# A change to a kernel

A Trainium2 kernel in raw Bass. Each change is traced through the code before it is run; then its result is given, and at the end why.

## The inputs

From the reference program:

~~~python
kernel_name = 'mk_vit_tower_d1_tok_img512_r4_0a3ec5'
~~~

The reference program's inputs, by name, type and shape:

~~~text
x: float32 [64, 3, 224, 224]
L0_tok_w: float32 [128, 768]
L0_tok_b: float32 [128]
L0_attn_Wq: float32 [512, 128]
L0_attn_Wkv: float32 [1024, 128]
L0_attn_Wo: float32 [128, 512]
L0_ffn_router_w: float32 [11, 128]
L0_ffn_W1: float32 [6, 128, 341]
L0_ffn_b1: float32 [6, 341]
L0_ffn_W2: float32 [6, 341, 128]
L0_ffn_b2: float32 [6, 128]
~~~

## The kernel

This version passes the check below. Parts that the changes do not touch are left out, as marked.

~~~python
import concourse.bass as bass
from concourse import mybir
from contextlib import ExitStack
P = 128
F32 = mybir.dt.float32
F32R = mybir.dt.float32r
U32 = mybir.dt.uint32
I32 = mybir.dt.int32
ALU = mybir.AluOpType
ACT = mybir.ActivationFunctionType
AX = mybir.AxisListType
IMAGES, CHANNELS, SIDE, PATCH = 64, 3, 224, 16
GRID = SIDE // PATCH
PLACES = GRID * GRID
D = 128
K_PATCH = CHANNELS * PATCH * PATCH
KT = K_PATCH // P
ROWS8 = P // PATCH
HEADS, DH = 8, 64
PAIRS = HEADS // 2
EXPERTS, FF, PARTS = 6, 341, 11
FT = -(-EXPERTS * FF // P)
FPAD = FT * P
FEW = EXPERTS // 2
FT_FEW = -(-FEW * FF // P)
EPS = 1e-5
MASKED = -1000000.0
TILES = PLACES * IMAGES // P
HALF_W = GRID // 2
CHUNKS = TILES // HALF_W
BODY = 2 * HALF_W
AHEAD = 3
PACK = AHEAD + 1
BEHIND = 2
START = BEHIND + 1
TURNS = (TILES - PACK - START) // BODY
HALVES = 2
IPAIRS = IMAGES // 2
PT = 2 * PLACES
HP = PLACES // 2
class Tile:
    def __init__(self, turn, k):
        self.turn, self.k = turn, k
    def plus(self, d):
        return Tile(self.turn, self.k + d)
    def count(self, per, extra):
        return self.turn * (per * BODY) + (per * self.k + extra)
    def looped(self):
        return not isinstance(self.turn, int)
    def real(self):
        return self.looped() or 0 <= self.k < TILES
def until(eng, sem, value):
    if not isinstance(value, int) or value > 0:
        eng.wait_ge(sem, value)
def steps(eng, step):
    for n in range(-PACK, START):
        step(Tile(0, n))
    with eng.Fori(0, TURNS) as turn:
        for n in range(START, START + BODY):
            step(Tile(turn, n))
    for n in range(START + TURNS * BODY, TILES + BEHIND):
        step(Tile(0, n))
class Pair:
    def __init__(self, turn, k):
        self.turn, self.k = turn, k
    def plus(self, d):
        return Pair(self.turn, self.k + d)
    def count(self, per, extra):
        return self.turn * (2 * per) + (per * self.k + extra)
    def number(self):
        return self.k if isinstance(self.turn, int) else None
    def first(self):
        return self.number() == 0
    def last(self):
        return self.number() == IPAIRS - 1
def pairs(eng, pair):
    for k in range(2):
        pair(Pair(0, k))
    with eng.Fori(0, (IPAIRS - 4) // 2) as turn:
        for k in range(2, 4):
            pair(Pair(turn, k))
    for k in range(IPAIRS - 2, IPAIRS):
        pair(Pair(0, k))
def build(nc, x, tok_w, tok_b, wq, wkv, wo, router_w, w1, b1, w2, b2, part_w, out):
    h1_dram = nc.dram_tensor("h1_dram", (IMAGES, PLACES, D), F32, kind="Internal").ap()
    ctx = ExitStack()
    with ctx:
        def sb(name, shape, dt=F32, at=ctx):
            return at.enter_context(nc.sbuf_tensor(name, shape, dt))
        def sem(name):
            return ctx.enter_context(nc.semaphore(name))
# ... lines 92 to 94 left out
        ident = sb("ident", [P, P])
# ... lines 96 to 101 left out
        eps = sb("eps", [P, 1])
        one = ExitStack()
# ... lines 104 to 118 left out
        h0 = sb("h0", [P, HALF_W, D], at=one)
        z = sb("z", [P, 2, D], at=one)
        zT = sb("zT", [P, HALF_W, P], at=one)
        zT_hi = sb("zT_hi", [P, 2, P], F32R, at=one)
        zT_lo = sb("zT_lo", [P, 2, P], F32R, at=one)
        kq = sb("kq", [P, HEADS, 2, P], at=one)
        vw = sb("vw", [P, 2, 2, PAIRS, D], at=one)
        sm = sb("sm", [P, 2, HEADS, IMAGES], at=one)
        pe_ = sb("pe_", [P, 2, HEADS, IMAGES], at=one)
        pT = sb("pT", [P, PAIRS, P], at=one)
        h1 = sb("h1", [P, 2, D], at=one)
        z2 = sb("z2", [P, 2, D], at=one)
        smax = sb("smax", [P, 2, HEADS], at=one)
        ssum = sb("ssum", [P, 2, HEADS], at=one)
        sinv = sb("sinv", [P, 2, HEADS], at=one)
        stats = sb("stats", [P, 2, 6], at=one)
        moments = sb("moments", [P, 2, 2], at=one)
        lnv = sb("lnv", [P, 2, 1], at=one)
        guess = sb("guess", [P, 2, 1], at=one)
        newt = sb("newt", [P, 2, 2], at=one)
        rstd = sb("rstd", [P, 2, 1], at=one)
        one.close()
        two = ExitStack()
        w1_hi = sb("w1_hi", [P, FPAD], F32R, at=two)
        w1_lo = sb("w1_lo", [P, FPAD], F32R, at=two)
        w2_hi = sb("w2_hi", [P, FT, D], F32R, at=two)
# ... lines 145 to 169 left out
        bank = [ctx.enter_context(nc.psum_tensor(f"bank{i}", [P, 512], F32)) for i in range(8)]
        xT_ps = bank[0:2]
        wide = bank[2:4]
        s_ps, t_ps, y_ps, h_ps = bank[4:8]
        tw_in, bias_in, attn_w_in, mlp_w_in = sem("tw_in"), sem("bias_in"), sem("attn_w_in"), sem("mlp_w_in")
        x_in = [sem("x_in0"), sem("x_in1")]
        consts, zeroed, prep_pe, prep_ev, prep_hi = \
            sem("consts"), sem("zeroed"), sem("prep_pe"), sem("prep_ev"), sem("prep_hi")
        packed = sem("packed")
        xT_ready, xT_done = sem("xT_ready"), sem("xT_done")
        proj_ready, h0_done = sem("proj_ready"), sem("h0_done")
        ln_vec = [sem("ln1_vec"), sem("ln2_vec")]
        ln_act = [sem("ln1_act"), sem("ln2_act")]
        z_ready, zT_ready, zT_done, zT_lo_done = \
            sem("z_ready"), sem("zT_ready"), sem("zT_done"), sem("zT_lo_done")
        kq_ready, kq_done = sem("kq_ready"), sem("kq_done")
        vw_ready, vw_done = sem("vw_ready"), sem("vw_done")
        s_ready, masked, max_done, shifted, exp_done, sum_done, inv_done, p_ready = \
            sem("s_ready"), sem("masked"), sem("max_done"), sem("shifted"), sem("exp_done"), \
            sem("sum_done"), sem("inv_done"), sem("p_ready")
        pT_ready, pT_done, pv_ready, h1_done = sem("pT_ready"), sem("pT_done"), sem("pv_ready"), sem("h1_done")
        h1_saved = [sem("h1_saved0"), sem("h1_saved1")]
        z2_ready, z2T_ready, z2T_done = sem("z2_ready"), sem("z2T_ready"), sem("z2T_done")
        route_vec, route_pe, route_act, route_pool = \
            sem("route_vec"), sem("route_pe"), sem("route_act"), sem("route_pool")
        w_hi_done, w_lo_done = sem("w_hi_done"), sem("w_lo_done")
        zp_hi_done, zp_ready = sem("zp_hi_done"), sem("zp_ready")
        up_ready, gelu_done, gw_hi_done, gw_ready, down_done = \
            sem("up_ready"), sem("gelu_done"), sem("gw_hi_done"), sem("gw_ready"), sem("down_done")
# ... lines 199 to 203 left out
        def load_x(eng, r, half):
            for a in range(2):
                src = x[:, :, bass.ds((2 * r + a) * PATCH, PATCH), half * HALF_W * PATCH:(half + 1) * HALF_W * PATCH]
                src = src.rearrange("b c y w -> b c y w")
                for c in range(CHANNELS):
                    eng.dma_start(xbuf[a * IMAGES:(a + 1) * IMAGES, half, c * PATCH:(c + 1) * PATCH, :],
                                  src[:, c, :, :]).then_inc(x_in[half], 16)
        X_DMAS = 2 * CHANNELS * 16
        def by_use(eng, mlp):
            used = eng.value_load(late_used[0:1, 0:1], min_val=0, max_val=1)
            with eng.If(used < 1):
                mlp(FT_FEW)
            with eng.Else():
                mlp(FT)
        @block.sync
        def _(sp):
            load_x(sp, 0, 0)
            load_x(sp, 0, 1)
            def save_h1(m):
                sp.wait_ge(h1_done, m.count(1, 1))
                r2 = m.k // GRID * 2
                w = m.k % GRID
                for a in range(2):
                    place = m.turn * (2 * GRID) + ((r2 + a) * GRID + w)
                    sp.dma_start(h1_dram[:, bass.ds(place, 1), :].rearrange("b o d -> b (o d)"),
                                 h1[a * IMAGES:(a + 1) * IMAGES, m.k % 2, :]).then_inc(h1_saved[m.k % 2], 16)
            def step(n):
                m = n.plus(AHEAD)
                if m.real() and m.k % HALF_W == HALF_W - 1 and (m.looped() or m.k + BODY < TILES):
                    sp.wait_ge(packed, m.count(1, 1))
                    load_x(sp, m.turn + (m.k // BODY + 1), m.k // HALF_W % 2)
                if n.plus(-1).real():
                    save_h1(n.plus(-1))
            steps(sp, step)
            for k in range(2):
                sp.wait_ge(h1_saved[k], 32 * TILES // 2)
            def load_h1(j):
                if j.number() not in (0, 1):
                    sp.wait_ge(o_done, j.count(1, -1))
                for b in range(2):
                    img = j.count(2, b)
                    sp.dma_start(h1_in[:, j.k % 2, 2 * b:2 * b + 2, :],
                                 h1_dram[bass.ds(img, 1), :, :].rearrange("o (p a) d -> (o p) a d", a=2)
                                 ).then_inc(h1_loaded[j.k % 2], 16)
            def save(j):
                sp.wait_ge(o_done, j.count(1, 1))
                for b in range(2):
                    img = j.count(2, b)
                    sp.dma_start(out[bass.ds(img, 1), :, :].rearrange("o (p a) d -> (o p) a d", a=2),
                                 o_sb[:, j.k % 2, 2 * b:2 * b + 2, :]).then_inc(o_saved[j.k % 2], 16)
            def pair(j):
                load_h1(j)
                if not j.first():
                    save(j.plus(-1))
                if j.last():
                    save(j)
# ... lines 260 to 263 left out
        def _(pool):
            pool.memset(ident[:, :], 0.0).then_inc(zeroed, 1)
            pool.memset(mask[:, :, :], 3.0e38).then_inc(zeroed, 1)
            pool.memset(eps[:, :], EPS).then_inc(consts, 1)
            pool.memset(b1_rows[:, :], 0.0).then_inc(zeroed, 1)
            pool.memset(w1_raw[:, EXPERTS * FF:FPAD], 0.0).then_inc(zeroed, 1)
# ... lines 270 to 279 left out
            def step(n):
                b = n.k % 2
                if n.real():
                    pool.wait_ge(max_done, n.count(1, 1))
                    pool.tensor_tensor(sm[:, b, :, :], sm[:, b, :, :],
                                       smax[:, b, :].unsqueeze(2).to_broadcast([P, HEADS, IMAGES]),
                                       ALU.subtract).then_inc(shifted, 1)
                if n.real():
                    pool.wait_ge(inv_done, n.count(1, 1))
                    pool.tensor_tensor(pe_[:, b, :, :], pe_[:, b, :, :],
                                       sinv[:, b, :].unsqueeze(2).to_broadcast([P, HEADS, IMAGES]),
                                       ALU.mult).then_inc(p_ready, 1)
            steps(pool, step)
            pool.wait_ge(z2T_done, TILES)
            for k in range(2):
                pool.wait_ge(h1_saved[k], 32 * TILES // 2)
            pool.memset(onehot[:, :], 1.0).then_inc(route_pool, 1)
            pool.iota(places[:, :], pattern=[[1, PARTS]], base=0, channel_multiplier=0,
# ... lines 298 to 308 left out
            def mlp(tiles):
                def weigh(j, t):
                    pool.wait_ge(gelu_done, j.count(tiles, t + 1))
                    if not (j.first() and t < 4):
                        pool.wait_ge(down_done, j.count(tiles, t - 3))
                    if t == 0:
                        pool.wait_ge(ewp_ready, j.count(1, 1))
                    pool.tensor_tensor(gw_hi[:, t % 4, :].rearrange("p (b s) -> p b s", b=2),
                                       g[:, t % 4, :].rearrange("p (b s) -> p b s", b=2),
                                       ewp[:, j.k % 2, t, :].unsqueeze(2).to_broadcast([P, 2, PLACES]),
                                       ALU.mult).then_inc(gw_hi_done, 1)
                def pair(j):
                    for t in range(tiles):
                        weigh(j, t)
# ... lines 323 to 326 left out
        def _(act):
            act.dma_start(tw_raw[:, :], tok_w).then_inc(tw_in, 16)
            act.dma_start(tok_bias[:, :], tok_b.partition_broadcast(P)).then_inc(bias_in, 16)
            for dst, src in ((wq_raw, wq), (wk_raw, wkv[0:HEADS * DH, :]), (wv_raw, wkv[HEADS * DH:2 * HEADS * DH, :])):
                act.dma_start(dst[:, :, :], src.rearrange("(t p) j -> p t j", p=P)).then_inc(attn_w_in, 16)
            act.dma_start(wo_raw[:, :], wo).then_inc(attn_w_in, 16)
            act.wait_ge(zeroed, 5)
# ... lines 334 to 347 left out
            for i in range(2):
                act.wait_ge(prep_pe, i + 1)
                act.activation(twT[:, 3 * i:3 * i + 3, :], bank[i][:, 0:3 * P].rearrange("p (k e) -> p k e", e=D),
                               ACT.Copy).then_inc(prep_ev, 1)
            for q in range(2):
                act.wait_ge(prep_pe, 4 + q)
                act.activation(qk_hi[:, q, :, :], bank[4 + q][:, :].rearrange("p (k e) -> p k e", e=D),
                               ACT.Copy, scale=DH ** -0.5).then_inc(prep_hi, 1)
            def log(m, which):
                act.wait_ge(ln_vec[which], m.count(5, 2))
                act.activation(lnv[:, which, :], moments[:, which, 1:2], ACT.Ln, bias=eps[:, 0:1]).then_inc(ln_act[which], 1)
            def exp(m, which):
                act.wait_ge(ln_act[which], m.count(2, 1))
                act.activation(guess[:, which, :], lnv[:, which, :], ACT.Exp, scale=-0.5).then_inc(ln_act[which], 1)
            def take_x(m, h):
                act.wait_ge(xT_ready, m.count(2, h + 1))
                until(act, proj_ready, m.count(1, 0))
                act.activation(xT[:, h, :, :], xT_ps[h][:, 0:3 * P].rearrange("p (k t) -> p k t", t=P),
                               ACT.Copy).then_inc(xT_done, 1)
            def take_vw(n, a):
                act.wait_ge(vw_ready, n.count(2, a + 1))
                if a == 0:
                    until(act, pv_ready, n.count(1, -1))
                act.activation(vw[:, n.k % 2, a, :, :], wide[a][:, :].rearrange("p (t f) -> p t f", f=D),
                               ACT.Copy).then_inc(vw_done, 1)
            def take_kq(m, i):
                act.wait_ge(kq_ready, m.count(2, i + 1))
                if i == 0:
                    until(act, s_ready, m.count(1, 0))
                act.activation(kq[:, 2 * i:2 * i + 2, :, :],
                               wide[i % 2][:, :].rearrange("p (h a t) -> p h a t", a=2, t=P),
                               ACT.Copy).then_inc(kq_done, 1)
            act.wait_ge(consts, 1)
            def step(n):
                emb, nrm, key, prev, last = n.plus(AHEAD), n.plus(2), n.plus(1), n.plus(-1), n.plus(-BEHIND)
                pair_due = n.k % 2 == 1 and key.real()
                if emb.real():
                    take_x(emb, 0)
                if last.real():
                    log(last, 1)
                if emb.real():
                    take_x(emb, 1)
                if last.real():
                    exp(last, 1)
                if n.real():
                    take_vw(n, 0)
                if nrm.real():
                    act.wait_ge(zT_ready, nrm.count(1, 1))
                    act.activation(zT_hi[:, nrm.k % 2, :], t_ps[:, 0:P], ACT.Copy)
                    act.activation(zT[:, nrm.k % HALF_W, :], t_ps[:, 0:P], ACT.Copy).then_inc(zT_done, 1)
                if n.real():
                    take_vw(n, 1)
                    act.wait_ge(shifted, n.count(1, 1))
                    until(act, pT_ready, n.count(1, -1))
                    act.activation(pe_[:, n.k % 2, :, :], sm[:, n.k % 2, :, :], ACT.Exp).then_inc(exp_done, 1)
                if prev.real():
                    act.wait_ge(pT_ready, prev.count(1, 1))
                    act.activation(pT[:, :, :], t_ps[:, :].rearrange("p (t q) -> p t q", q=P), ACT.Copy).then_inc(pT_done, 1)
                if pair_due:
                    take_kq(key, 0)
                if emb.real():
                    log(emb, 0)
                    exp(emb, 0)
                if pair_due:
                    for i in range(1, PAIRS):
                        take_kq(key, i)
                if last.real():
                    act.wait_ge(z2T_ready, last.count(1, 1))
                    w0 = last.turn * (2 * GRID) + (last.k // GRID * 2 * GRID + last.k % GRID)
                    for a in range(2):
                        act.activation(z2T[:, :, bass.ds(w0 + a * GRID, 1)].rearrange("p b o -> p (b o)"),
                                       h_ps[:, a * IMAGES:(a + 1) * IMAGES], ACT.Copy).then_inc(z2T_done, 1)
            steps(act, step)
            act.wait_ge(mlp_w_in, 8 * 16)
            act.wait_ge(p_ready, TILES)
            act.wait_ge(h1_saved[0], 32 * TILES // 2)
            act.wait_ge(h1_saved[1], 32 * TILES // 2)
            act.activation(w1_hi[:, :], w1_raw[:, :], ACT.Copy).then_inc(w_hi_done, 1)
            act.activation(w2_hi[:, :, :], w2_raw[:, :, :], ACT.Copy).then_inc(w_hi_done, 1)
            act.wait_ge(route_vec, 3)
            act.activation(gate[:, 1, 0:PARTS], gate[:, 0, 0:PARTS], ACT.Exp, bias=gate[:, 2, 8:9]).then_inc(route_act, 1)
            def mlp(tiles):
                def gelu(j, t):
                    act.wait_ge(up_ready, j.count(tiles, t + 1))
                    if not (j.first() and t < 4):
                        act.wait_ge(gw_ready, j.count(tiles, t - 3))
                    act.activation(g[:, t % 4, :], bank[t % 4][:, 0:PT], ACT.Gelu,
                                   bias=b1_col[:, t:t + 1]).then_inc(gelu_done, 1)
                def split_z(j):
                    until(act, up_ready, j.count(tiles, -tiles))
                    act.activation(zp_hi[:, j.k % 2, :],
                                   z2T[:, bass.ds(j.count(2, 0), 2), :].rearrange("p b t -> p (b t)"),
                                   ACT.Copy).then_inc(zp_hi_done, 1)
                def take_y(j):
                    act.wait_ge(down_done, j.count(tiles, tiles))
                    if not j.first():
                        act.wait_ge(o_ready, j.count(1, 0))
                    for b in range(2):
                        act.activation(yT[:, j.k % 2, b * PLACES:(b + 1) * PLACES],
                                       bank[4 + j.k % 2][:, b * PLACES:(b + 1) * PLACES], ACT.Identity,
                                       bias=b2p[:, j.k % 2, b:b + 1]).then_inc(yT_done, 1)
                def pair(j):
                    for t in range(tiles):
                        gelu(j, t)
                        if t == 1 and not j.last():
                            split_z(j.plus(1))
                        if t == 3 and not j.first():
                            take_y(j.plus(-1))
                    if j.last():
                        take_y(j)
                pairs(act, pair)
            act.activation(zp_hi[:, 0, :], z2T[:, 0:2, :].rearrange("p b t -> p (b t)"), ACT.Copy).then_inc(zp_hi_done, 1)
            act.wait_ge(route_vec, 19)
            act.wait_ge(late_known, 1)
            by_use(act, mlp)
        @block.tensor
        def _(pe):
            def mm3(o, a_hi, a_lo, b_hi, b_lo, start, stop):
                pe.matmul(o, a_hi, b_hi, start=start, stop=False)
                pe.matmul(o, a_lo, b_hi, start=False, stop=False)
                return pe.matmul(o, a_hi, b_lo, start=False, stop=stop)
# ... lines 469 to 490 left out
            pe.transpose(bank[3][:, 0:FT], b1_rows[:, :], ident[0:FT, 0:FT])
            pe.transpose(bank[3][:, 64:64 + PARTS], router_sb[:, :], ident[0:PARTS, 0:PARTS]).then_inc(prep_pe, 1)
            pe.wait_ge(prep_ev, 9)
            def turn_x(m, h):
                if h == 0:
                    pe.wait_ge(packed, m.count(1, 1))
                until(pe, xT_done, m.count(2, h - 1))
                for k in range(3):
                    row = (3 * h + k) * ROWS8
                    mm = pe.transpose(xT_ps[h][:, k * P:(k + 1) * P],
                                      patch[:, m.k % 2, row:row + ROWS8, :].rearrange("p r c -> p (r c)"), ident[:, :])
                mm.then_inc(xT_ready, 1)
            def project(m):
                pe.wait_ge(xT_done, m.count(2, 2))
                until(pe, z2T_done, m.count(2, -2 * 5))
                for k in range(KT):
                    h, kk = k // 3, k % 3
                    mm = pe.matmul(h_ps[:, 0:D], xT[:, h, kk, :], twT[:, k, :], start=(k == 0), stop=(k == KT - 1))
                mm.then_inc(proj_ready, 1)
            def turn_z(m):
                pe.wait_ge(z_ready, m.count(1, 1))
                until(pe, pT_done, m.count(1, -3))
                pe.transpose(t_ps[:, 0:P], z[:, m.k % 2, :], ident[:, :]).then_inc(zT_ready, 1)
            def keys(m, i):
                if i == 0:
                    pe.wait_ge(zT_lo_done, m.count(1, 2))
                if i < 2:
                    if m.looped() or m.k > 0:
                        pe.wait_ge(vw_done, m.count(2, i - 1))
                else:
                    pe.wait_ge(kq_done, m.count(2, i - 1))
                for q in range(2):
                    mm = mm3(wide[i % 2][:, q * 2 * P:(q + 1) * 2 * P], qk_hi[:, q, i, :], qk_lo[:, q, i, :],
                             zT_hi[:, :, :].rearrange("p a t -> p (a t)"), zT_lo[:, :, :].rearrange("p a t -> p (a t)"),
                             True, True)
                mm.then_inc(kq_ready, 1)
            def values(n, a):
                if n.k % 2 == 0:
                    pe.wait_ge(kq_done, n.count(2, a + 3))
                else:
                    pe.wait_ge(vw_done, n.count(2, a - 1))
                lhs = zT[:, n.k % HALF_W, a * IMAGES:(a + 1) * IMAGES]
                for q in range(2):
                    mm = pe.matmul(wide[a][q * IMAGES:(q + 1) * IMAGES, :], lhs, vo[:, q, :, :], start=True, stop=True)
                mm.then_inc(vw_ready, 1)
            def scores(n):
                pe.wait_ge(kq_done, n.count(2, 4 - n.k % 2 * 2))
                until(pe, masked, n.count(1, 0))
                for a in range(2):
                    t = slice(a * IMAGES, (a + 1) * IMAGES)
                    mm = pe.matmul(s_ps[t, :], zT[:, n.k % HALF_W, t], kq[:, :, n.k % 2, t], start=True, stop=True)
                mm.then_inc(s_ready, 1)
            def turn_p(m):
                pe.wait_ge(p_ready, m.count(1, 1))
                pe.wait_ge(zT_done, m.count(1, 4) if m.looped() else min(m.k + 4, TILES))
                for t in range(PAIRS):
                    mm = pe.transpose(t_ps[:, t * P:(t + 1) * P], pe_[:, m.k % 2, 2 * t:2 * t + 2, :].rearrange("p h k -> p (h k)"), ident[:, :])
                mm.then_inc(pT_ready, 1)
            def mix(m):
                pe.wait_ge(pT_done, m.count(1, 1))
                pe.wait_ge(vw_done, m.count(2, 2))
                until(pe, h1_done, m.count(1, 0))
                for t in range(PAIRS):
                    for a in range(2):
                        s = slice(a * IMAGES, (a + 1) * IMAGES)
                        mm = pe.matmul(y_ps[s, 0:D], pT[:, t, s], vw[:, m.k % 2, a, t, :],
                                       start=(t == 0), stop=(t == PAIRS - 1))
                mm.then_inc(pv_ready, 1)
            def turn_z2(m):
                pe.wait_ge(z2_ready, m.count(1, 1))
                h0_seen = m.count(1, 6) if m.looped() else min(m.k + 6, TILES)
                pe.wait_ge(h0_done, h0_seen)
                pe.transpose(h_ps[:, 0:P], z2[:, m.k % 2, :], ident[:, :]).then_inc(z2T_ready, 1)
            def step(n):
                emb, nrm, key, prev, last = n.plus(AHEAD), n.plus(2), n.plus(1), n.plus(-1), n.plus(-BEHIND)
                pair_due = n.k % 2 == 1 and key.real()
                if n.real():
                    scores(n)
                if emb.real():
                    turn_x(emb, 0)
                    turn_x(emb, 1)
                if n.real():
                    values(n, 0)
                if nrm.real():
                    turn_z(nrm)
                if n.real():
                    values(n, 1)
                if prev.real():
                    turn_p(prev)
                if emb.real():
                    project(emb)
                if pair_due:
                    keys(key, 0)
                    keys(key, 1)
                if prev.real():
                    mix(prev)
                if pair_due:
                    keys(key, 2)
                    keys(key, 3)
                if last.real():
                    turn_z2(last)
            steps(pe, step)
            pe.wait_ge(route_vec, 1)
            pe.wait_ge(z2T_done, 2 * TILES)
            pe.matmul(bank[6][0:IMAGES, 0:PARTS], zsum[:, :], routerT[:, :], start=True, stop=True).then_inc(route_pe, 1)
            pe.wait_ge(route_vec, 13)
            pe.transpose(bank[6][0:PARTS, 0:IMAGES], gate[:, 7, 0:PARTS], ident[0:IMAGES, 0:IMAGES]).then_inc(route_pe, 1)
            pe.wait_ge(route_vec, 14)
            pe.matmul(bank[6][0:EXPERTS, 0:IMAGES], part_sb[:, :], gateT[:, :], start=True, stop=True).then_inc(route_pe, 1)
# ... lines 600 to 609 left out
                def up(j, t):
                    if t == 0:
                        pe.wait_ge(zp_ready, j.count(1, 1))
                    if not (j.first() and t < 4):
                        pe.wait_ge(gelu_done, j.count(tiles, t - 3))
                    f = slice(t * P, (t + 1) * P)
                    mm3(bank[t % 4][:, 0:PT], w1_hi[:, f], w1_lo[:, f], zp_hi[:, j.k % 2, :], zp_lo[:, j.k % 2, :],
                        True, True).then_inc(up_ready, 1)
                def down(j, t):
                    pe.wait_ge(gw_ready, j.count(tiles, t + 1))
                    if t == 0 and j.number() not in (0, 1):
                        pe.wait_ge(yT_done, j.count(2, -2))
                    mm = mm3(bank[4 + j.k % 2][:, 0:PT], w2_hi[:, t, :], w2_lo[:, t, :], gw_hi[:, t % 4, :],
                             gw_lo[:, t % 4, :], t == 0, t == tiles - 1)
                    mm.then_inc(down_done, 1)
                    return mm
                def turn_y(j):
                    pe.wait_ge(yT_done, j.count(2, 2))
                    if not j.first():
                        pe.wait_ge(o_done, j.count(1, 0))
                    for b in range(2):
                        for a in range(2):
                            c = 2 * b + a
                            mm = pe.transpose(bank[6][0:HP, c * D:(c + 1) * D],
                                              yT[:, j.k % 2, b * PLACES + a:(b + 1) * PLACES:2], ident[:, :])
                    mm.then_inc(o_ready, 1)
# ... lines 636 to 638 left out
                def pair(j):
                    for t in range(tiles):
                        if t + lead < tiles:
                            up(j, t + lead)
                        elif not j.last():
                            up(j.plus(1), t + lead - tiles)
                        down(j, t)
                        if t == 5 and not j.first():
                            turn_y(j.plus(-1))
                    if j.last():
                        turn_y(j)
# ... lines 650 to 654 left out
        def _(dve):
            dve.wait_ge(prep_pe, 3)
            dve.tensor_copy(woT[:, :, :], bank[2][:, :].rearrange("p (t f) -> p t f", f=D)).then_inc(prep_ev, 1)
            for q in range(2):
                dve.wait_ge(prep_hi, 1 + q)
                dve.scalar_tensor_tensor(out=qk_lo[:, q, :, :], in0=bank[4 + q][:, :].rearrange("p (k e) -> p k e", e=D),
                                         scalar=DH ** -0.5, in1=qk_hi[:, q, :, :].bitcast(F32), op0=ALU.mult,
                                         op1=ALU.subtract).then_inc(prep_ev, 1)
            for q in range(2):
                dve.wait_ge(prep_pe, 6 + q)
                dve.tensor_copy(vo[:, q, :, :], bank[6 + q][:, :].rearrange("p (t f) -> p t f", f=D)).then_inc(prep_ev, 1)
            dve.wait_ge(prep_pe, 8)
            dve.tensor_copy(b1_col[:, :], bank[3][:, 0:FT]).then_inc(prep_ev, 1)
            dve.tensor_copy(routerT[:, :], bank[3][:, 64:64 + PARTS]).then_inc(prep_ev, 1)
            dve.wait_ge(bias_in, 16)
            dve.wait_ge(consts, 4)
            def stats_of(which, src):
                dve.bn_stats(stats[:, which, :], src).then_inc(ln_vec[which], 1)
            def moments_of(which):
                dve.bn_aggr(moments[:, which, :], stats[:, which, :]).then_inc(ln_vec[which], 1)
            def norm_apply(m, which, src, dst, done):
                y = guess[:, which, 0:1]
                dve.wait_ge(ln_act[which], m.count(2, 2))
                dve.tensor_scalar(newt[:, which, 0:1], moments[:, which, 1:2], EPS, y, ALU.add, ALU.mult).then_inc(ln_vec[which], 1)
                dve.wait_ge(ln_vec[which], m.count(5, 3))
                dve.tensor_scalar(newt[:, which, 1:2], newt[:, which, 0:1], y, -0.5, ALU.mult, ALU.mult).then_inc(ln_vec[which], 1)
                dve.wait_ge(ln_vec[which], m.count(5, 4))
                dve.tensor_scalar(rstd[:, which, :], newt[:, which, 1:2], 1.5, y, ALU.add, ALU.mult).then_inc(ln_vec[which], 1)
                dve.wait_ge(ln_vec[which], m.count(5, 5))
                dve.tensor_scalar(dst, src, moments[:, which, 0:1], rstd[:, which, 0:1], ALU.subtract, ALU.mult).then_inc(done, 1)
            def pack(m):
                c, w = m.k // HALF_W % 2, m.k % HALF_W
                if w == 0:
                    dve.wait_ge(x_in[c], m.turn * X_DMAS + X_DMAS * (m.k // BODY + 1))
                until(dve, xT_ready, m.count(2, -2))
                dve.tensor_copy(patch[:, m.k % 2, :, :], xbuf[:, c, :, w * PATCH:(w + 1) * PATCH]).then_inc(packed, 1)
            def step(n):
                emb, nrm, last = n.plus(AHEAD), n.plus(2), n.plus(-BEHIND)
                b = n.k % 2
                if last.real():
                    dve.wait_ge(pv_ready, last.count(1, 1))
                    k = last.k // 2
                    until(dve, h1_saved[last.k % 2], last.turn * (16 * BODY) + 32 * k)
                    dve.tensor_tensor(h1[:, last.k % 2, :], y_ps[:, 0:D], h0[:, last.k % HALF_W, :], ALU.add).then_inc(h1_done, 1)
                    dve.wait_ge(h1_done, last.count(1, 1))
                    stats_of(1, h1[:, last.k % 2, :])
                    until(dve, ln_vec[1], last.count(5, 1))
                if n.real():
                    dve.wait_ge(s_ready, n.count(1, 1))
                    until(dve, exp_done, n.count(1, -1))
                    dve.tensor_tensor(sm[:, b, :, :], s_ps[:, :].rearrange("p (h k) -> p h k", k=IMAGES),
                                      mask[:, :, :], ALU.min).then_inc(masked, 1)
                if last.real():
                    moments_of(1)
                if n.real():
                    dve.wait_ge(masked, n.count(1, 1))
                    dve.tensor_reduce(smax[:, b, :], sm[:, b, :, :], AX.X, ALU.max).then_inc(max_done, 1)
                if last.real():
                    norm_apply(last, 1, h1[:, last.k % 2, :], z2[:, last.k % 2, :], z2_ready)
                if nrm.real():
                    dve.wait_ge(zT_done, nrm.count(1, 1))
                    dve.tensor_tensor(zT_lo[:, nrm.k % 2, :], zT[:, nrm.k % HALF_W, :],
                                      zT_hi[:, nrm.k % 2, :].bitcast(F32), ALU.subtract).then_inc(zT_lo_done, 1)
                if n.real():
                    dve.wait_ge(exp_done, n.count(1, 1))
                    dve.tensor_reduce(ssum[:, b, :], pe_[:, b, :, :], AX.X, ALU.add).then_inc(sum_done, 1)
                if n.real():
                    dve.wait_ge(sum_done, n.count(1, 1))
                    dve.reciprocal(sinv[:, b, :], ssum[:, b, :]).then_inc(inv_done, 1)
                if emb.real():
                    dve.wait_ge(proj_ready, emb.count(1, 1))
                    dve.tensor_tensor(h0[:, emb.k % HALF_W, :], h_ps[:, 0:D], tok_bias[:, :], ALU.add).then_inc(h0_done, 1)
                    dve.wait_ge(h0_done, emb.count(1, 1))
                    stats_of(0, h0[:, emb.k % HALF_W, :])
                    dve.wait_ge(ln_vec[0], emb.count(5, 1))
                if n.plus(PACK).real():
                    pack(n.plus(PACK))
                if emb.real():
                    moments_of(0)
                    norm_apply(emb, 0, h0[:, emb.k % HALF_W, :], z[:, emb.k % 2, :], z_ready)
            steps(dve, step)
            rv = [0]
            def link(ins):
                rv[0] += 1
                ins.then_inc(route_vec, 1)
            dve.wait_ge(z2T_done, 2 * TILES)
            dve.wait_ge(p_ready, TILES)
            dve.wait_ge(h1_saved[0], 32 * TILES // 2)
            dve.wait_ge(h1_saved[1], 32 * TILES // 2)
            link(dve.tensor_reduce(zsum[:, :], z2T[:, :, :], AX.X, ALU.add))
            dve.wait_ge(w_hi_done, 1)
            dve.tensor_tensor(w1_lo[:, :], w1_raw[:, :], w1_hi[:, :].bitcast(F32), ALU.subtract).then_inc(w_lo_done, 1)
# ... lines 747 to 769 left out
            dve.tensor_scalar(gate[:, 6, 0:PARTS], places[:, :], gate[:, 2, 15:16], gate[:, 4, 1:2],
                              ALU.is_equal, ALU.mult).then_inc(w_lo_done, 1)
            dve.wait_ge(route_vec, 12)
            dve.wait_ge(w_lo_done, 3)
            dve.tensor_tensor(gate[:, 7, 0:PARTS], gate[:, 5, 0:PARTS], gate[:, 6, 0:PARTS], ALU.add).then_inc(w_lo_done, 1)
            dve.wait_ge(w_lo_done, 4)
            link(dve.tensor_scalar(gate[:, 7, 0:PARTS], gate[:, 7, 0:PARTS], gate[:, 2, 12:13], None, ALU.mult))
# ... lines 777 to 783 left out
            dve.wait_ge(route_pe, 4)
            dve.tensor_reduce(late_w[:, 0:1], bank[7][0:1, 0:IMAGES], AX.X, ALU.add).then_inc(late_vec, 1)
            dve.wait_ge(late_vec, 1)
            dve.tensor_scalar(late_used[:, :], late_w[:, 0:1], 0.0, None, ALU.is_gt).then_inc(late_known, 1)
# ... lines 788 to 793 left out
            def weights_of(j):
                img = j.count(2, 0)
                dve.tensor_copy(b2p[:, j.k % 2, :], b2w[:, bass.ds(img, 2)])
                dve.tensor_copy(ewp[:, j.k % 2, :, :], ew_unit[:, :, bass.ds(img, 2)]).then_inc(ewp_ready, 1)
            def split_z(j):
                b = j.k % 2
                src = z2T[:, bass.ds(j.count(2, 0), 2), :].rearrange("p b t -> p (b t)")
                dve.wait_ge(zp_hi_done, j.count(1, 1))
                dve.tensor_tensor(zp_lo[:, b, :], src, zp_hi[:, b, :].bitcast(F32), ALU.subtract).then_inc(zp_ready, 1)
            def add_h1(j):
                dve.wait_ge(o_ready, j.count(1, 1))
                k = j.k // 2
                dve.wait_ge(h1_loaded[j.k % 2], j.turn * 32 + 32 * (k + 1))
                until(dve, o_saved[j.k % 2], j.turn * 32 + 32 * k)
                dve.tensor_tensor(o_sb[:, j.k % 2, :, :], bank[6][0:HP, :].rearrange("p (c d) -> p c d", d=D),
                                  h1_in[:, j.k % 2, :, :], ALU.add).then_inc(o_done, 1)
            def mlp(tiles):
                def weigh(j, t):
# ... lines 812 to 823 left out
                def pair(j):
                    for t in range(tiles):
                        weigh(j, t)
                        if t == 2 and not j.last():
                            split_z(j.plus(1))
                        if t == 4 and not j.last():
                            weights_of(j.plus(1))
                        if t == 6 and not j.first():
                            add_h1(j.plus(-1))
                    if j.last():
                        add_h1(j)
# ... lines 835 to 838 left out
_INS = ['x', 'L0_tok_w', 'L0_tok_b', 'L0_attn_Wq', 'L0_attn_Wkv', 'L0_attn_Wo', 'L0_ffn_router_w', 'L0_ffn_W1',
        'L0_ffn_b1', 'L0_ffn_W2', 'L0_ffn_b2']
_PARTITIONS = [(6,), (5, 1), (4, 2), (4, 1, 1), (3, 3), (3, 2, 1), (3, 1, 1, 1), (2, 2, 2), (2, 2, 1, 1),
               (2, 1, 1, 1, 1), (1, 1, 1, 1, 1, 1)]
def kernel(**inputs):
# ... lines 844 to 849 left out
    for name in _INS:
        a = _np.ascontiguousarray(inputs[name])
        arrays[f"in_{name}"] = a
        args.append(nc.dram_tensor(f"in_{name}", a.shape, _mybir.dt.from_np(a.dtype), kind="ExternalInput").ap())
# ... lines 854 to 858 left out
    args.append(nc.dram_tensor("in_part_w", table.shape, F32, kind="ExternalInput").ap())
    out = nc.dram_tensor("out_0", (IMAGES, PLACES, D), F32, kind="ExternalOutput").ap()
# ... lines 861 to 864 left out
~~~

## The check

Each version is built for the chip and then run in the instruction-level simulator with its race detector on. The run must end, and the outputs must be finite and agree with the reference within bounds. A version can fail by a data race, a semaphore race, a deadlock, NaN or inf, wrong values, a read of memory that it has not written, or a refusal by the build. The simulator fills memory that was never written with NaN and refuses most reads of bytes that still belong to an earlier tile.

## Change 1, to the kernel above

~~~diff
--- before.py
+++ after.py
@@ -49,6 +49,9 @@
         return not isinstance(self.turn, int)
     def real(self):
         return self.looped() or 0 <= self.k < TILES
+def norms(n):
+    first, second = n.plus(AHEAD).real(), n.plus(-1).real()
+    return slice(0 if first else 1, 2 if second else 1)
 def until(eng, sem, value):
     if not isinstance(value, int) or value > 0:
         eng.wait_ge(sem, value)
@@ -135,7 +138,7 @@
         moments = sb("moments", [P, 2, 2], at=one)
         lnv = sb("lnv", [P, 2, 1], at=one)
         guess = sb("guess", [P, 2, 1], at=one)
-        newt = sb("newt", [P, 2, 2], at=one)
+        newt = sb("newt", [P, 2, 2, 1], at=one)
         rstd = sb("rstd", [P, 2, 1], at=one)
         one.close()
         two = ExitStack()
@@ -178,8 +181,9 @@
         packed = sem("packed")
         xT_ready, xT_done = sem("xT_ready"), sem("xT_done")
         proj_ready, h0_done = sem("proj_ready"), sem("h0_done")
-        ln_vec = [sem("ln1_vec"), sem("ln2_vec")]
-        ln_act = [sem("ln1_act"), sem("ln2_act")]
+        stats_done = [sem("stats1_done"), sem("stats2_done")]
+        moments_done, log_done, guess_done = sem("moments_done"), sem("log_done"), sem("guess_done")
+        newton = sem("newton")
         z_ready, zT_ready, zT_done, zT_lo_done = \
             sem("z_ready"), sem("zT_ready"), sem("zT_done"), sem("zT_lo_done")
         kq_ready, kq_done = sem("kq_ready"), sem("kq_done")
@@ -353,12 +357,12 @@
                 act.wait_ge(prep_pe, 4 + q)
                 act.activation(qk_hi[:, q, :, :], bank[4 + q][:, :].rearrange("p (k e) -> p k e", e=D),
                                ACT.Copy, scale=DH ** -0.5).then_inc(prep_hi, 1)
-            def log(m, which):
-                act.wait_ge(ln_vec[which], m.count(5, 2))
-                act.activation(lnv[:, which, :], moments[:, which, 1:2], ACT.Ln, bias=eps[:, 0:1]).then_inc(ln_act[which], 1)
-            def exp(m, which):
-                act.wait_ge(ln_act[which], m.count(2, 1))
-                act.activation(guess[:, which, :], lnv[:, which, :], ACT.Exp, scale=-0.5).then_inc(ln_act[which], 1)
+            def guess_rstd(n):
+                w = norms(n)
+                act.wait_ge(moments_done, n.count(1, AHEAD + 1))
+                act.activation(lnv[:, w, :], moments[:, w, 1:2], ACT.Ln, bias=eps[:, 0:1]).then_inc(log_done, 1)
+                act.wait_ge(log_done, n.count(1, AHEAD + 1))
+                act.activation(guess[:, w, :], lnv[:, w, :], ACT.Exp, scale=-0.5).then_inc(guess_done, 1)
             def take_x(m, h):
                 act.wait_ge(xT_ready, m.count(2, h + 1))
                 until(act, proj_ready, m.count(1, 0))
@@ -383,33 +387,23 @@
                 pair_due = n.k % 2 == 1 and key.real()
                 if emb.real():
                     take_x(emb, 0)
-                if last.real():
-                    log(last, 1)
-                if emb.real():
                     take_x(emb, 1)
-                if last.real():
-                    exp(last, 1)
                 if n.real():
                     take_vw(n, 0)
-                if nrm.real():
-                    act.wait_ge(zT_ready, nrm.count(1, 1))
-                    act.activation(zT_hi[:, nrm.k % 2, :], t_ps[:, 0:P], ACT.Copy)
-                    act.activation(zT[:, nrm.k % HALF_W, :], t_ps[:, 0:P], ACT.Copy).then_inc(zT_done, 1)
-                if n.real():
-                    take_vw(n, 1)
                     act.wait_ge(shifted, n.count(1, 1))
                     until(act, pT_ready, n.count(1, -1))
                     act.activation(pe_[:, n.k % 2, :, :], sm[:, n.k % 2, :, :], ACT.Exp).then_inc(exp_done, 1)
                 if prev.real():
                     act.wait_ge(pT_ready, prev.count(1, 1))
                     act.activation(pT[:, :, :], t_ps[:, :].rearrange("p (t q) -> p t q", q=P), ACT.Copy).then_inc(pT_done, 1)
+                if nrm.real():
+                    act.wait_ge(zT_ready, nrm.count(1, 1))
+                    act.activation(zT_hi[:, nrm.k % 2, :], y_ps[:, 0:P], ACT.Copy)
+                    act.activation(zT[:, nrm.k % HALF_W, :], y_ps[:, 0:P], ACT.Copy).then_inc(zT_done, 1)
+                if n.real():
+                    take_vw(n, 1)
                 if pair_due:
-                    take_kq(key, 0)
-                if emb.real():
-                    log(emb, 0)
-                    exp(emb, 0)
-                if pair_due:
-                    for i in range(1, PAIRS):
+                    for i in range(PAIRS):
                         take_kq(key, i)
                 if last.real():
                     act.wait_ge(z2T_ready, last.count(1, 1))
@@ -417,6 +411,8 @@
                     for a in range(2):
                         act.activation(z2T[:, :, bass.ds(w0 + a * GRID, 1)].rearrange("p b o -> p (b o)"),
                                        h_ps[:, a * IMAGES:(a + 1) * IMAGES], ACT.Copy).then_inc(z2T_done, 1)
+                if emb.real() or prev.real():
+                    guess_rstd(n)
             steps(act, step)
             act.wait_ge(mlp_w_in, 8 * 16)
             act.wait_ge(p_ready, TILES)
@@ -509,8 +505,8 @@
                 mm.then_inc(proj_ready, 1)
             def turn_z(m):
                 pe.wait_ge(z_ready, m.count(1, 1))
-                until(pe, pT_done, m.count(1, -3))
-                pe.transpose(t_ps[:, 0:P], z[:, m.k % 2, :], ident[:, :]).then_inc(zT_ready, 1)
+                until(pe, h1_done, m.count(1, -3))
+                pe.transpose(y_ps[:, 0:P], z[:, m.k % 2, :], ident[:, :]).then_inc(zT_ready, 1)
             def keys(m, i):
                 if i == 0:
                     pe.wait_ge(zT_lo_done, m.count(1, 2))
@@ -542,7 +538,7 @@
                 mm.then_inc(s_ready, 1)
             def turn_p(m):
                 pe.wait_ge(p_ready, m.count(1, 1))
-                pe.wait_ge(zT_done, m.count(1, 4) if m.looped() else min(m.k + 4, TILES))
+                until(pe, pT_done, m.count(1, 0))
                 for t in range(PAIRS):
                     mm = pe.transpose(t_ps[:, t * P:(t + 1) * P], pe_[:, m.k % 2, 2 * t:2 * t + 2, :].rearrange("p h k -> p (h k)"), ident[:, :])
                 mm.then_inc(pT_ready, 1)
@@ -550,6 +546,7 @@
                 pe.wait_ge(pT_done, m.count(1, 1))
                 pe.wait_ge(vw_done, m.count(2, 2))
                 until(pe, h1_done, m.count(1, 0))
+                pe.wait_ge(zT_done, m.count(1, 4) if m.looped() else min(m.k + 4, TILES))
                 for t in range(PAIRS):
                     for a in range(2):
                         s = slice(a * IMAGES, (a + 1) * IMAGES)
@@ -571,12 +568,11 @@
                     turn_x(emb, 1)
                 if n.real():
                     values(n, 0)
-                if nrm.real():
-                    turn_z(nrm)
-                if n.real():
                     values(n, 1)
                 if prev.real():
                     turn_p(prev)
+                if nrm.real():
+                    turn_z(nrm)
                 if emb.real():
                     project(emb)
                 if pair_due:
@@ -668,19 +664,20 @@
             dve.tensor_copy(routerT[:, :], bank[3][:, 64:64 + PARTS]).then_inc(prep_ev, 1)
             dve.wait_ge(bias_in, 16)
             dve.wait_ge(consts, 4)
-            def stats_of(which, src):
-                dve.bn_stats(stats[:, which, :], src).then_inc(ln_vec[which], 1)
-            def moments_of(which):
-                dve.bn_aggr(moments[:, which, :], stats[:, which, :]).then_inc(ln_vec[which], 1)
-            def norm_apply(m, which, src, dst, done):
-                y = guess[:, which, 0:1]
-                dve.wait_ge(ln_act[which], m.count(2, 2))
-                dve.tensor_scalar(newt[:, which, 0:1], moments[:, which, 1:2], EPS, y, ALU.add, ALU.mult).then_inc(ln_vec[which], 1)
-                dve.wait_ge(ln_vec[which], m.count(5, 3))
-                dve.tensor_scalar(newt[:, which, 1:2], newt[:, which, 0:1], y, -0.5, ALU.mult, ALU.mult).then_inc(ln_vec[which], 1)
-                dve.wait_ge(ln_vec[which], m.count(5, 4))
-                dve.tensor_scalar(rstd[:, which, :], newt[:, which, 1:2], 1.5, y, ALU.add, ALU.mult).then_inc(ln_vec[which], 1)
-                dve.wait_ge(ln_vec[which], m.count(5, 5))
+            def newton_step(n):
+                w = norms(n)
+                y = guess[:, w, :]
+                dve.wait_ge(guess_done, n.count(1, AHEAD + 1))
+                dve.scalar_tensor_tensor(out=newt[:, w, 0, :], in0=moments[:, w, 1:2], scalar=EPS, in1=y,
+                                         op0=ALU.add, op1=ALU.mult).then_inc(newton, 1)
+                dve.wait_ge(newton, n.count(3, 3 * AHEAD + 1))
+                dve.scalar_tensor_tensor(out=newt[:, w, 1, :], in0=newt[:, w, 0, :], scalar=-0.5, in1=y,
+                                         op0=ALU.mult, op1=ALU.mult).then_inc(newton, 1)
+                dve.wait_ge(newton, n.count(3, 3 * AHEAD + 2))
+                dve.scalar_tensor_tensor(out=rstd[:, w, :], in0=newt[:, w, 1, :], scalar=1.5, in1=y,
+                                         op0=ALU.add, op1=ALU.mult).then_inc(newton, 1)
+                dve.wait_ge(newton, n.count(3, 3 * AHEAD + 3))
+            def norm_apply(which, src, dst, done):
                 dve.tensor_scalar(dst, src, moments[:, which, 0:1], rstd[:, which, 0:1], ALU.subtract, ALU.mult).then_inc(done, 1)
             def pack(m):
                 c, w = m.k // HALF_W % 2, m.k % HALF_W
@@ -689,49 +686,52 @@
                 until(dve, xT_ready, m.count(2, -2))
                 dve.tensor_copy(patch[:, m.k % 2, :, :], xbuf[:, c, :, w * PATCH:(w + 1) * PATCH]).then_inc(packed, 1)
             def step(n):
-                emb, nrm, last = n.plus(AHEAD), n.plus(2), n.plus(-BEHIND)
+                emb, nrm, prev, last = n.plus(AHEAD), n.plus(AHEAD - 1), n.plus(-1), n.plus(-BEHIND)
                 b = n.k % 2
-                if last.real():
-                    dve.wait_ge(pv_ready, last.count(1, 1))
-                    k = last.k // 2
-                    until(dve, h1_saved[last.k % 2], last.turn * (16 * BODY) + 32 * k)
-                    dve.tensor_tensor(h1[:, last.k % 2, :], y_ps[:, 0:D], h0[:, last.k % HALF_W, :], ALU.add).then_inc(h1_done, 1)
-                    dve.wait_ge(h1_done, last.count(1, 1))
-                    stats_of(1, h1[:, last.k % 2, :])
-                    until(dve, ln_vec[1], last.count(5, 1))
                 if n.real():
                     dve.wait_ge(s_ready, n.count(1, 1))
                     until(dve, exp_done, n.count(1, -1))
                     dve.tensor_tensor(sm[:, b, :, :], s_ps[:, :].rearrange("p (h k) -> p h k", k=IMAGES),
                                       mask[:, :, :], ALU.min).then_inc(masked, 1)
-                if last.real():
-                    moments_of(1)
-                if n.real():
                     dve.wait_ge(masked, n.count(1, 1))
                     dve.tensor_reduce(smax[:, b, :], sm[:, b, :, :], AX.X, ALU.max).then_inc(max_done, 1)
+                if nrm.real() or last.real():
+                    newton_step(n.plus(-1))
+                if nrm.real():
+                    norm_apply(0, h0[:, nrm.k % HALF_W, :], z[:, nrm.k % 2, :], z_ready)
                 if last.real():
-                    norm_apply(last, 1, h1[:, last.k % 2, :], z2[:, last.k % 2, :], z2_ready)
+                    norm_apply(1, h1[:, last.k % 2, :], z2[:, last.k % 2, :], z2_ready)
+                if n.real():
+                    dve.wait_ge(exp_done, n.count(1, 1))
+                    dve.tensor_reduce(ssum[:, b, :], pe_[:, b, :, :], AX.X, ALU.add).then_inc(sum_done, 1)
+                    dve.wait_ge(sum_done, n.count(1, 1))
+                    dve.reciprocal(sinv[:, b, :], ssum[:, b, :]).then_inc(inv_done, 1)
                 if nrm.real():
                     dve.wait_ge(zT_done, nrm.count(1, 1))
                     dve.tensor_tensor(zT_lo[:, nrm.k % 2, :], zT[:, nrm.k % HALF_W, :],
                                       zT_hi[:, nrm.k % 2, :].bitcast(F32), ALU.subtract).then_inc(zT_lo_done, 1)
-                if n.real():
-                    dve.wait_ge(exp_done, n.count(1, 1))
-                    dve.tensor_reduce(ssum[:, b, :], pe_[:, b, :, :], AX.X, ALU.add).then_inc(sum_done, 1)
-                if n.real():
-                    dve.wait_ge(sum_done, n.count(1, 1))
-                    dve.reciprocal(sinv[:, b, :], ssum[:, b, :]).then_inc(inv_done, 1)
                 if emb.real():
                     dve.wait_ge(proj_ready, emb.count(1, 1))
                     dve.tensor_tensor(h0[:, emb.k % HALF_W, :], h_ps[:, 0:D], tok_bias[:, :], ALU.add).then_inc(h0_done, 1)
                     dve.wait_ge(h0_done, emb.count(1, 1))
-                    stats_of(0, h0[:, emb.k % HALF_W, :])
-                    dve.wait_ge(ln_vec[0], emb.count(5, 1))
+                    dve.bn_stats(stats[:, 0, :], h0[:, emb.k % HALF_W, :]).then_inc(stats_done[0], 1)
+                if prev.real():
+                    dve.wait_ge(pv_ready, prev.count(1, 1))
+                    until(dve, h1_saved[prev.k % 2], prev.turn * (16 * BODY) + 32 * (prev.k // 2))
+                    dve.tensor_tensor(h1[:, prev.k % 2, :], y_ps[:, 0:D], h0[:, prev.k % HALF_W, :], ALU.add).then_inc(h1_done, 1)
+                    dve.wait_ge(h1_done, prev.count(1, 1))
+                    dve.bn_stats(stats[:, 1, :], h1[:, prev.k % 2, :]).then_inc(stats_done[1], 1)
+                if emb.real():
+                    dve.wait_ge(stats_done[0], emb.count(1, 1))
+                if prev.real():
+                    dve.wait_ge(stats_done[1], prev.count(1, 1))
                 if n.plus(PACK).real():
                     pack(n.plus(PACK))
-                if emb.real():
-                    moments_of(0)
-                    norm_apply(emb, 0, h0[:, emb.k % HALF_W, :], z[:, emb.k % 2, :], z_ready)
+                for which, tile in ((0, emb), (1, prev)):
+                    if tile.real():
+                        mom = dve.bn_aggr(moments[:, which, :], stats[:, which, :])
+                if emb.real() or prev.real():
+                    mom.then_inc(moments_done, 1)
             steps(dve, step)
             rv = [0]
             def link(ins):
~~~

### Trace

1. Hunks in order.
 - `norms(n)`: new slice over index `which`, from `n+3` and `n-1`.
 - `newt`: [P,2,2] becomes [P,2,2,1], same bytes.
 - Semaphores: `ln_vec`, `ln_act` go; `stats_done[2]`, `moments_done`, `log_done`, `guess_done`, `newton` come.
 - ScalarE: `log`/`exp` become `guess_rstd(n)`, at step end. The zT copies move after pT and read `y_ps` (bank 6).
 - TensorE: `turn_z` writes `y_ps`, waits `h1_done`, runs after `turn_p`. `turn_p` waits `pT_done`; `mix` gains the `zT_done` wait; `values(n,1)` moves up.
 - VectorE: `newton_step`, `norm_apply` at the next step's start; h1 moves from `last` to `prev`; two `bn_aggr` share one increment.

2. Constants: TILES=98, BODY=14, TURNS=6. Steps run -4..2, the loop covers 3..86, the tail 87..99.

3. Does `moments_done` match its waits? `mom.then_inc(moments_done, 1)` fires when n+3 or n-1 is real, so for n=-3..98. After step n the value is n+4, and `act.wait_ge(moments_done, n.count(1, AHEAD + 1))` asks n+4. At n=-3 that is 1; in turn 2 with k=5 it is 28+9=37; at n=98 it is 102. `log_done` and `guess_done` follow one for one. Each has a single incrementing engine.

4. `newton_step(n.plus(-1))` runs when n+2 or n-2 is real, n=-2..99. With n'=n-1 it waits `guess_done` ≥ n'+4: 1 at n=-2, 102 at n=99. `newton` waits 3n'+10, 3n'+11, 3n'+12: for n'=-3 these are 1, 2, 3. Exact.

5. Do the slices cover what was written? n'=-3..0 gives 0:1, 1..94 gives 0:2, 95..98 gives 1:2. The `bn_aggr` loop uses the same two conditions, and `norm_apply(0)` at step n handles n+2, which was `emb` at n-1; `norm_apply(1)` handles n-2, which was `prev` at n-1. No unwritten column is read.

6. Operand shapes: `moments[:, w, 1:2]`, `guess[:, w, :]`, `newt[:, w, 0, :]` and `rstd[:, w, :]` are all [P,|w|,1], fp32, SBUF, starting at partition 0, so the Trainium skill's VectorE warning about two SBUF inputs in different quadrants does not bite. The arithmetic is (var+eps)y, times -0.5y, then (+1.5)y: the former Newton step.

7. The first `bn_aggr` has no increment; can ScalarE read `moments[:,0]` early? The second follows on the strict-FIFO VectorE queue and its increment fires on completion. Both write the same small tile with the same work. The kernel has this shape in `zT_hi` then `zT...then_inc(zT_done, 1)`, both consumed by VectorE. `stats_done[0]` and `stats_done[1]` are both waited before the reads of `stats`.

8. Overwrites of the small tiles. `guess` is rewritten at ScalarE step n+1 only after `moments_done` n+5, which VectorE posts after `dve.wait_ge(newton, ... + 3)` of that step. `moments` was read by ScalarE before `guess_done`, already waited. `norm_apply` reads `moments` and `rstd` ahead of their next writers, and in between VectorE waits for an increment of a later instruction of its own (`sum_done`, `h0_done` or `h1_done`).

9. Bank 6 is now shared. `turn_z(n+2)` at step n: could it overwrite a `mix` result unread? The last was `mix(n-2)`; `until(pe, h1_done, m.count(1, -3))` asks n-1, so tile n-2 has been added. At n=2, m=4, it asks 1, tile 0. At n≤1 no earlier mix exists.

10. Could `mix(n-1)` overwrite z^T before ScalarE copies it? It waits `zT_done` ≥ (n-1)+4 = n+3, tile n+2 included; in the tail the minimum gives 98. Closed by that line.

11. Could `turn_z(1)` overwrite tile 0's z^T, with `h1_done` skipped? `z_ready` for tile 1 comes at VectorE step -1, after step -2 waited `dve.wait_ge(zT_done, nrm.count(1, 1))` = 1. The same link holds for every m. VectorE's own read of bank 6 follows `pv_ready`, hence the ScalarE read, so no bank collision. Transpose and accumulation groups never interleave, so the bits cleared by a transpose cost nothing.

12. Bank 5: `turn_p(m)` waits `pT_done` ≥ m, the preceding copy. `pT` itself is single: pT_ready(m) follows `mix(m-1)` in TensorE order.

13. `z`: slot reuse needs `turn_z(nrm-2)` done; VectorE waited zT_done for nrm-1 one step before. `z2`: the write of tile n-2 needs `turn_z2(n-4)`; `s_ready(n)` comes from step n, later than it. For n=98, 99, `pv_ready` of tiles 96, 97 at the previous step follows `turn_z2(94)`, `(95)`.

14. Bank 7 in the tail, n≥95, without `project`: is `turn_z2(93)` after ScalarE's copy of tile 92? `z2_ready` needs `guess_done` from `guess_rstd(94)`, placed after that copy. `project(m)` in the early steps needs `packed(m)`, issued after the `h0_done` wait of m-1.

15. h1: `until(dve, h1_saved[prev.k % 2], prev.turn * (16 * BODY) + 32 * (prev.k // 2))`. Tile 5 asks 64, two earlier odd tiles at 32. Per turn 224 = 7·32. h0 slots span n-1..n+3, five of seven.

16. Is there a cycle? Step n on ScalarE: take_x, vw0, exp, pT, zT, vw1, kq, z2T, guess. TensorE: scores, turn_x, values, turn_p, turn_z, project, keys 0-1, mix, keys 2-3, turn_z2. VectorE: mask, newton, norms, sums, zT_lo, h0, h1, pack, moments. exp needs `shifted`, from VectorE's first work; turn_z needs z_ready, needing guess of step n-1; keys need zT_lo and vw_done, both after zT; h1 needs mix, which needs zT and pT; guess comes last and needs VectorE's end, which needs nothing later on ScalarE. `turn_z2` needs z2_ready and h0_done, both free of ScalarE's end. pack(n+4) needs turn_x(n+2), step n-1. SP's save of tile n-3 needs only VectorE step n-2. No edge runs backwards.

17. `values(n,1)` directly after `values(n,0)`: bank 3 is guarded by kq_done 2n+4 for even n, vw_done 2n for odd n. zT_hi slots: ScalarE has passed `take_kq` of all four before rewriting them.

18. Phase two reuses the memory. ScalarE's own last z2T copy of tile 97 implies z2 and all Newton work ended. GpSimd and SP continue on `h1_saved`, after h1(97), when only statistics, z2 and the end of the norm for tile 97 (plus the z2 read of 96) may be open; that was so before, when h1(97) also preceded them. Those tiles' overlays are in left-out lines and are not judged.

19. Weighing: counts, slices, banks and order all close. The riskiest new access is `turn_z` into `y_ps` beside `mix`, closed by `until(pe, h1_done, m.count(1, -3))` and the `zT_done` wait in `mix`. The remaining doubt is the unseen overlay and the shared `bn_aggr` increment. The forecast is that the version should pass.

Verdict before the run: it passes the check (chance of passing: 88 in 100).

### Result

The version passed the check.

## Why change 1 passed

A near version failed with a data race:

~~~text
PsumBankConflict: PSUM bank conflict (core 0): PE WRITE(bank7) and the earlier Activation READ(bank7) both use PSUM bank 7, partitions 0-31, and nothing orders them: the earlier instruction is Activation instruction #26 and engine PE is only synchronized with Activation instructions through #24.
Prior Instruction I-1335 : ACT Activation out=[dt.float32@zT_set:[[896, 128], [1, 128]]] in=[dt.float32@bank7_set+128:[[512, 128], [1, 128]], 0, 1, 0] func=ActivationFunctionType.Copy  update:S[zT_done]++1
[cut]
~~~

From that version to this one:

~~~diff
--- before.py
+++ after.py
@@ -399,6 +399,6 @@
                 if nrm.real():
                     act.wait_ge(zT_ready, nrm.count(1, 1))
-                    act.activation(zT_hi[:, nrm.k % 2, :], h_ps[:, P:2 * P], ACT.Copy)
-                    act.activation(zT[:, nrm.k % HALF_W, :], h_ps[:, P:2 * P], ACT.Copy).then_inc(zT_done, 1)
+                    act.activation(zT_hi[:, nrm.k % 2, :], y_ps[:, 0:P], ACT.Copy)
+                    act.activation(zT[:, nrm.k % HALF_W, :], y_ps[:, 0:P], ACT.Copy).then_inc(zT_done, 1)
                 if n.real():
                     take_vw(n, 1)
@@ -506,6 +506,6 @@
             def turn_z(m):
                 pe.wait_ge(z_ready, m.count(1, 1))
-                until(pe, zT_done, m.count(1, 0))
-                pe.transpose(h_ps[:, P:2 * P], z[:, m.k % 2, :], ident[:, :]).then_inc(zT_ready, 1)
+                until(pe, h1_done, m.count(1, -3))
+                pe.transpose(y_ps[:, 0:P], z[:, m.k % 2, :], ident[:, :]).then_inc(zT_ready, 1)
             def keys(m, i):
                 if i == 0:
@@ -547,4 +547,5 @@
                 pe.wait_ge(vw_done, m.count(2, 2))
                 until(pe, h1_done, m.count(1, 0))
+                pe.wait_ge(zT_done, m.count(1, 4) if m.looped() else min(m.k + 4, TILES))
                 for t in range(PAIRS):
                     for a in range(2):
~~~

The riskiest access is the z transpose, moved into bank 6 (`y_ps`) beside `mix`. The deciding rule is in the Trainium skill's page "PSUM — Partial Sum Buffer": two engines may not use one bank and quadrant at once, even at disjoint columns, so order must be made per bank.

Two lines make it. `turn_z(n+2)` waits `until(pe, h1_done, m.count(1, -3))`, that is n-1, so the sum of tile n-2 has been read. `mix(n-1)` waits `pe.wait_ge(zT_done, m.count(1, 4) ...)`, that is n+3, so ScalarE has copied z of tile n+2. Between successive transposes, VectorE's wait on `zT_done` precedes the next `z_ready`.

The near version put the transpose in `h_ps[:, P:2 * P]`. Its message names the Activation read at `bank7_set+128` that increments `zT_done`, against a PE write to bank 7. The PE instruction is cut off. It is likely `project`, which follows `turn_z`, writes `h_ps[:, 0:D]` and waits only for `xT_done` and older `z2T_done`; neither covers that step's zT copy. Its `until(pe, zT_done, m.count(1, 0))` protected only the previous transpose. In the kernel before the change, z used bank 5, which `project` never wrote, and `turn_p` waited for `zT_done`.

The trace in hindsight. The forecast was right. Steps 9 to 11 decided it: they close both directions on bank 6, with numbers that recount correctly.

Step 16 has a slip: "keys need zT_lo and vw_done, both after zT". `keys(key, 0)` waits `vw_done` 2n+1, met by `take_vw(n, 0)`, which precedes the zT copy; only 2n+2 comes after it. The absence of a cycle stands.

Step 14 covers bank 7 only at the ends; in the middle `project` waits `z2T_done` 2n-4, covering tile n-3. Step 18 left the overlays unjudged because their lines are left out. The run settles, for the simulator, those overlays and step 7's shared `bn_aggr` increment, but not the chip.

To carry over. When a PSUM result moves into a bank that other work uses, list every TensorE write to that bank, whatever its columns, and find for each a wait that covers the last read by ScalarE or VectorE.
